# A change to a kernel

A Trainium2 kernel in raw Bass. Each change is traced through the code before it is run; then its result is given, and at the end why.

## The inputs

The reference program's inputs, by name, type and shape:

~~~text
L0_attn_base: bfloat16 [8, 512, 256]
L0_attn_Wq: bfloat16 [256, 256]
L0_attn_bq: bfloat16 [256]
L0_attn_Wk: bfloat16 [256, 256]
L0_attn_bk: bfloat16 [256]
L0_attn_Wv: bfloat16 [256, 256]
L0_attn_bv: bfloat16 [256]
L0_attn_Wo: bfloat16 [256, 256]
L0_attn_bo: bfloat16 [256]
L0_ffn_gate_w: float32 [8, 256]
L0_ffn_gate_b: float32 [8]
L0_ffn_w1: bfloat16 [8, 176, 256]
L0_ffn_w2: bfloat16 [8, 256, 176]
L0_ffn_w3: bfloat16 [8, 176, 256]
L0_ffn_sw1: bfloat16 [176, 256]
L0_ffn_sw2: bfloat16 [256, 176]
L0_ffn_sw3: bfloat16 [176, 256]
L1_attn_W_in: float32 [1280, 256]
L1_attn_W_dt: float32 [512, 128]
L1_attn_b_dt: float32 [512]
L1_attn_conv_w: float32 [512, 1, 4]
L1_attn_conv_b: float32 [512]
L1_attn_A_log: float32 [512, 16]
L1_attn_D_param: float32 [512]
L1_attn_W_out: float32 [256, 512]
L1_ffn_W_fc: float32 [1024, 256]
L1_ffn_W_proj: float32 [256, 1024]
~~~

## The kernel

This version passes the check below. Parts that the changes do not touch are left out, as marked.

~~~python
from contextlib import ExitStack
import concourse.bass as bass
from concourse import mybir
F32 = mybir.dt.float32
BF16 = mybir.dt.bfloat16
ALU = mybir.AluOpType
ACT = mybir.ActivationFunctionType
AX = mybir.AxisListType
P = 128
NBATCH = 8
T = 512
NT = T // P
D = 256
# ... lines 14 to 16 left out
NEXP = 8
INTER = 176
ROUTED = NEXP * INTER
HID = ROUTED + INTER
MCH = (HID + P - 1) // P
RCH = ROUTED // P
LASTM = HID - (MCH - 1) * P
# ... lines 24 to 29 stand in the diff
FF = 1024
FM = FF // P
GROUP = 64
PER = 64
EPER = 2 * PER
LPER = 3 * PER
BPER = 4 * PER
# ... lines 37 to 42 left out
class Seq:
    def __init__(self, n, reg=None, unit=PER):
        self.n, self.reg, self.par, self.unit = n, reg, n % 2, unit
    def count(self, per, c):
        if self.reg is None:
            return self.n * per + c
        return (self.reg if per == self.unit else self.reg * (per // self.unit)) + (self.n * per + c)
    def moved(self, by):
        return Seq(self.n + by, self.reg, self.unit)
def tile_at(s, n):
    return (s, n) if 0 <= n < PER else (s.moved(1), n - PER) if n >= PER else (s.moved(-1), n + PER)
def exists(s):
    return s.reg is not None or 0 <= s.n < NBATCH
def is_seq(s, n):
    return s.reg is None and s.n == n
def wait(eng, sem, value):
    if not (isinstance(value, int) and value <= 0):
        eng.wait_ge(sem, value)
def counted(eng, value):
    return value if isinstance(value, int) else eng.to_reg(value)
def rounds_norm(site, add=None):
# ... lines 64 to 72 left out
def rounds_norm_bf16(site, add=None):
# ... lines 74 to 85 left out
    for at, e, step in steps:
        out[at].append((e, step))
    return out
def early_rounds():
# ... lines 90 to 94 left out
    steps = [(0, "V", "v_bias"), (1, "V", "v_relu")]
# ... lines 96 to 115 left out
def late_rounds():
    steps = []
    for i in range(MCH):
        at, routed = 3 * i, i >= MCH - RCH
# ... lines 120 to 126 left out
    steps = [(0, "P", "dt"), (0, "P", "bm"), (0, "V", "x4_zero"), (1, "A", "dt_out"), (1, "V", "b_hi"), (1, "P", ("c", 0)),
             (2, "V", "b_rest"), (2, "A", ("c_out", 0)), (3, "V", "b_mid"), (3, "P", ("c", 1)), (3, "S", ("c_store", 0)),
             (4, "V", "b_lo"), (4, "A", ("c_out", 1)), (4, "P", ("c", 2)), (5, "P", "b_turn"), (5, "A", ("c_out", 2)),
             (5, "S", ("c_store", 1)), (6, "A", "b_turned"), (6, "S", ("c_store", 2)), (6, "P", "xs"),
             (7, "P", ("c", 3)), (7, "A", ("x4", 0)), (8, "A", ("c_out", 3)),
             (9, "S", ("c_store", 3)), (9, "A", ("x4", 1)), (9, "P", ("conv", 0)),
             (10, "P", ("conv", 1)), (11, "P", ("conv", 2)), (13, "P", ("conv", 3))]
    for i in range(CT):
        steps += [(10 + i + (i == 3), "A", ("x_tanh", i)), (11 + i + (i == 3), "A", ("x_one", i)),
                  (12 + i + (i == 3), "V", ("u", i))]
# ... lines 137 to 145 stand in the diff
    r = [[("V", ("gated_y", CT - 1))]]
    r += [[("P", ("wout", 0))], [("A", ("w_out", 0))], [("P", ("wout", 1))], [("A", ("w_out", 1))]]
    r += rounds_norm("w", "G") + rounds_norm("f")
    r += [[("P", ("f_turn", 0))], [("A", ("f_turned", 0))], [("P", ("f_turn", 1))], [("A", ("f_turned", 1))]]
    steps = []
    for i in range(FM):
        steps += [(2 * i, "P", ("fc", i)), (2 * i + 1, "A", ("relu", i)), (2 * i + 2, "A", ("square", i))]
# ... lines 153 to 177 left out
EARLY, LATE, BACK, QUANT, GATE = early_rounds(), late_rounds(), back_rounds(), quant_rounds(), gate_rounds()
# ... lines 179 to 197 left out
def place_of(rounds, step):
    return next(k for k, rnd in enumerate(rounds) if any(st == step for _, st in rnd))
def places(rounds):
    at = {}
    for r in rounds:
        for e, step in r:
# ... lines 204 to 213 left out
              ("wo", 0): ("pv_out", 1), ("wo", 1): ("wo_out", 0), "y_turn": ("wo_out", 1), "gate": "y_turned",
              "cw_turn": "gate_abs"}
# ... lines 216 to 221 stand in the diff
            return ctx.enter_context(nc.sbuf_tensor(name, shape, dt))
        def sem(name):
            return ctx.enter_context(nc.semaphore(name))
# ... lines 225 to 236 left out
        wout = sb("wout", [P, CT, D])
        fcT = sb("fcT", [P, KD, FF])
        pjT = sb("pjT", [P, FM, D])
        idf = sb("idf", [P, P])
# ... lines 241 to 254 stand in the diff
        x_in = sb("x_in", [P, NT, D], BF16)
        xn = sb("xn", [P, NT, D], BF16)
        xT = sb("xT", [P, KD, T], BF16)
        cwT = sb("cwT", [3 * NEXP, T], BF16)
        x1 = sb("x1", [P, 2, NT, D], BF16)
        x2 = sb("x2", [P, 2, NT, D], BF16)
# ... lines 261 to 267 stand in the diff
        state = sb("state", [P, NS, T])
        prod = sb("prod", [P, NP, T])
        arena_e, arena_l, arena_b = (sb(n, [P, words]) for n, words in (("arena_e", 3584), ("arena_l", 4608), ("arena_b", 6656)))
        def view(arena, at, shape, dt=F32):
            n = 1
            for s in shape:
                n *= s
            words = n if dt == F32 else n // 2
            v = arena[:, at:at + words]
            if dt != F32:
                v = v.bitcast(dt)
            if len(shape) == 1:
                return v
            names = "abcd"[:len(shape)]
            return v.rearrange(f"p ({' '.join(names)}) -> p {' '.join(names)}", **dict(zip(names[1:], shape[1:])))
# ... lines 283 to 295 left out
        gs = view(arena_l, 3328, [2, T])
        dtl = view(arena_l, 0, [T])
        bp = view(arena_l, 512, [NT, 2, 2, 64], BF16)
        br = view(arena_l, 1024, [NT, 64])
        d_q = view(arena_l, 512, [2, T])
        cs = view(arena_l, 1536, [2, T])
# ... lines 302 to 307 stand in the diff
        hf = view(arena_b, 2560, [FM, T])
        tn = view(arena_b, 2560, [NT, D])
        zs = view(arena_b, 4608, [CT, T])
        st_f = view(arena_b, 0, [2048])
# ... lines 312 to 317 stand in the diff
        mask = du[:, 0, 0:NST]
        sites = ["x", "a", "y", "m", "h", "w", "f", "o"]
# ... lines 320 to 332 left out
        g_ab, g_rl, g_t, g_l, g_q, g_c, g_s, g_sp, g_sc, g_bi, g_rk, cw = (
            sb(f"g{i}", [P, NT, NEXP]) for i in range(12))
# ... lines 335 to 342 stand in the diff
        def xb(i):
            return ps_x[:, i, :].bitcast(BF16)
        early = {e: sem(f"early_{n}_done") for e, n in zip("PAVG", ("pe", "act", "dve", "pool"))}
        late = {e: sem(f"late_{n}_done") for e, n in zip("PAVG", ("pe", "act", "dve", "pool"))}
        back = {e: sem(f"back_{n}_done") for e, n in zip("PAVG", ("pe", "act", "dve", "pool"))}
# ... lines 348 to 353 stand in the diff
        scanned = sem("scanned")
        multiplied = sem("multiplied")
        reduced = sem("reduced")
        y_taken = sem("y_taken")
        c_spread = [sem(f"c_spread{i}") for i in range(8)]
        w_ident = sem("w_ident")
        w_attn = sem("w_attn")
        w_gate = sem("w_gate")
# ... lines 362 to 367 stand in the diff
        ready_a = sem("ready_a")
        ready_out = sem("ready_out")
        ready_in = sem("ready_in")
        ready_taps = sem("ready_taps")
# ... lines 372 to 386 stand in the diff
        def e_done(e, step, ins):
            last_inc(EARLY_AT, e, step, ins, early, EPER)
# ... lines 389 to 408 left out
        def norm_apply(site, dst, src, scale):
            for t in range(NT):
                ins = nc.scalar.activation(dst(t), src(t), ACT.Identity, bias=sh[site][:, t:t + 1],
                                           scale=scale[:, t:t + 1])
# ... lines 413 to 429 left out
        def early_pe(eng, s, step):
# ... lines 431 to 433 left out
            if name == "x_turn":
                wait(eng, early["A"], s.count(EPER, 0))
# ... lines 436 to 439 left out
            elif name == "qk":
                if i == 0 and is_seq(s, 0):
                    eng.wait_ge(w_attn, 16 * ATTN_N)
# ... lines 443 to 489 left out
        def late_pe(eng, s, step):
            name, i = parts_of(step)
            if name == "up1" or name == "up3":
                c = (i + RCH) % MCH
                m = LASTM if c == MCH - 1 else P
                if i == 0 and name == "up1":
                    eng.wait_ge(early["A"], ea(s, "A", "y_turned"))
                    wait(eng, late["A"], s.count(LPER, 0))
                    wait(eng, late["V"], s.count(LPER, 0))
                    if is_seq(s, 0):
                        eng.wait_ge(w_moe, 16 * MOE_N)
                if i > 0:
                    eng.wait_ge(late["V"], la(s, "V", ("silu" if name == "up1" else "gated", i - 1)))
                w, bank = (w1, 0) if name == "up1" else (w3, 1)
# ... lines 504 to 523 left out
            elif name == "dt":
                if is_seq(s, 0):
                    eng.wait_ge(ready_in, 1)
# ... lines 527 to 566 left out
            elif name == "d":
                if i == 0 and is_seq(s, 0):
                    eng.wait_ge(w_ssm, 16 * SSM_N)
                if i < 3:
                    eng.wait_ge(late["V"], la(s, "V", ("u", i + 1)))
                else:
                    eng.wait_ge(late["A"], la(s, "A", ("d_abs", 0)))
                ins = nc.tensor.matmul(ps_x[:, D_BANK[i], :], wdt[:, i * P:(i + 1) * P], dtl, start=True, stop=True)
            l_done("P", step, ins)
        def back_pe(eng, s, step):
            name, i = parts_of(step)
            if name == "z":
                if i > 0:
                    eng.wait_ge(back["V"], bk(s, "V", ("z_silu", i - 1)))
                else:
                    wait(eng, back["A"], s.count(BPER, 0))
                    wait(eng, back["V"], s.count(BPER, 0))
# ... lines 584 to 586 left out
            elif name == "wout":
                if i == 0:
                    if is_seq(s, 0):
                        eng.wait_ge(ready_out, 1)
                    eng.wait_ge(back["V"], bk(s, "V", ("gated_y", CT - 1)))
# ... lines 592 to 618 left out
        def scan_pe(eng, at, j, part):
            s, n = tile_at(at, j + 1)
            if part == 1 and exists(s):
# ... lines 622 to 639 stand in the diff
            if name == "x_turned":
                eng.wait_ge(early["P"], ea(s, "P", "x_turn"))
                ins = nc.scalar.copy(xeT, xb(XE).rearrange("p (k t) -> p k t", k=KD))
            elif name == "qk_out":
                eng.wait_ge(early["P"], ea(s, "P", ("qk", i)))
                ins = nc.scalar.copy((qT, kT)[i % 2][:, i // 2, :], ps_x[:, XE, :])
# ... lines 646 to 666 left out
            elif name == "y_turned":
                eng.wait_ge(early["P"], ea(s, "P", "y_turn"))
                wait(eng, late["P"], s.count(LPER, LATE_AT["P"][("up3", MCH - 1)] - LPER))
# ... lines 670 to 681 left out
            elif name == "cw_turned":
                eng.wait_ge(early["P"], ea(s, "P", "cw_turn"))
                wait(eng, late["P"], s.count(LPER, LATE_AT["P"][("weigh", MCH - 1)] - LPER))
                ins = nc.scalar.copy(cwT[:], xb(XE)[0:3 * NEXP, 0:T])
            e_done("A", step, ins)
        def late_act(eng, s, step):
            name, i = parts_of(step)
            act = nc.scalar.activation
            if i == "apply":
                eng.wait_ge(late["V"], la(s, "V", (name, "shift")))
                ins = norm_apply(name, lambda t: xn[:, t, :],
                                 (lambda t: half_bank(t // 2, t)) if name == "m" else lambda t: x2[:, s.par, t, :], rs[name])
            elif name == "tanh":
                eng.wait_ge(late["P"], la(s, "P", ("up1", i)))
                if i == 0:
                    wait(eng, late["V"], s.count(LPER, 0))
                if i >= 2:
                    eng.wait_ge(late["V"], la(s, "V", ("gated", i - 2)))
                m = LASTM if (i + RCH) % MCH == MCH - 1 else P
                ins = act(gs[0:m, i % 2, :], ps_x[0:m, 0, :], ACT.Tanh, scale=0.5)
            elif name == "h_turned":
                eng.wait_ge(late["P"], la(s, "P", "h_turn"))
                wait(eng, back["P"], s.count(BPER, BACK_AT["P"][("z", CT - 1)] - 2 * BPER))
                ins = nc.scalar.copy(hT[:, s.par], xb(2).rearrange("p (k t) -> p k t", k=KD))
# ... lines 706 to 708 left out
            elif name == "b_turned":
                eng.wait_ge(late["P"], la(s, "P", "b_turn"))
                wait(eng, b_spread, s.count(PER, -PER))
                ins = nc.scalar.copy(b_rows[:, s.par], xb(0).rearrange("p (k t) -> p k t", k=2))
            elif name == "c_out":
                eng.wait_ge(late["P"], la(s, "P", ("c", i)))
                wait(eng, c_stored[i % 2], s.count(PER, 32 * (i // 2)))
# ... lines 716 to 723 left out
            elif name == "x_tanh":
                eng.wait_ge(late["P"], la(s, "P", ("conv", i)))
                if i == 0:
                    wait(eng, back["P"], s.count(BPER, BACK_AT["P"][("wout", 1)] - 2 * BPER))
                    if is_seq(s, 0):
                        eng.wait_ge(w_ssm, 16 * SSM_N)
                        eng.wait_ge(ready_in, 1)
                ins = act(u[:, s.par, i, :], ps_x[:, CONV_BANK[i], :], ACT.Tanh, bias=cbh[:, i:i + 1], scale=0.5)
            elif name == "x_one":
                eng.wait_ge(late["A"], la(s, "A", ("x_tanh", i)))
# ... lines 734 to 753 stand in the diff
            if i == "apply":
                eng.wait_ge(back["V"], bk(s, "V", (name, "shift")))
                if name == "f":
                    eng.wait_ge(back["G"], bk(s, "G", ("w", "add")))
# ... lines 758 to 762 left out
            elif name == "w_out":
                eng.wait_ge(back["P"], bk(s, "P", ("wout", i)))
                if i == 0:
                    wait(eng, back["G"], s.count(BPER, 0))
# ... lines 767 to 776 left out
            elif name == "p_out":
                eng.wait_ge(back["P"], bk(s, "P", ("gram", i)))
                ins = nc.scalar.copy(po[:, i, :], ps_x[:, XB, 0:D + P])
            b_done("A", step, ins)
# ... lines 781 to 794 stand in the diff
            src = {"x": x_in, "a": yo, "y": x1[:, s.par]}
            def own(prev):
                eng.wait_ge(early["V"], ea(s, "V", prev))
            if i == "stats":
                if name == "x":
                    eng.wait_ge(x_loaded, s.count(PER, PER))
# ... lines 801 to 814 left out
            elif i == "center":
                if name == "x":
                    wait(eng, early["P"], s.count(EPER, 0))
                for t in range(NT):
                    ins = ts(xe[:, t, :], src[name][:, t, :], mb[name][:, t:t + 1], None, ALU.subtract)
            elif i == "inverse":
                eng.wait_ge(early["G"], ea(s, "G", (name, "root")))
# ... lines 822 to 875 left out
            elif name == "gate_bias":
                eng.wait_ge(early["G"], ea(s, "G", "gate_root"))
# ... lines 878 to 910 left out
        def late_dve(eng, s, step):
            name, i = parts_of(step)
            ts, tt, stt = nc.vector.tensor_scalar, nc.vector.tensor_tensor, nc.vector.scalar_tensor_tensor
            src = {"m": lambda t: half_bank(t // 2, t), "h": lambda t: x2[:, s.par, t, :]}
            def own(prev):
                eng.wait_ge(late["V"], la(s, "V", prev))
# ... lines 917 to 932 left out
            elif i == "shift":
                eng.wait_ge(late["G"], la(s, "G", (name, "rstd")))
                ins = norm_shift(name, rs[name])
            elif i == "add":
                eng.wait_ge(late["A"], la(s, "A", ("m", "apply")))
                wait(eng, back["G"], s.count(BPER, BACK_AT["G"][("w", "add")] - 2 * BPER))
                ins = tt(x2[:, s.par], x1[:, s.par], xn[:], ALU.add)
            elif name in ("silu", "weighted", "gated"):
# ... lines 941 to 947 left out
                elif name == "weighted":
                    own(("silu", i))
                    eng.wait_ge(late["P"], la(s, "P", ("weigh", i)))
                    ins = tt(g, g, ps_x[:, 2, :], ALU.mult)
                else:
                    own(("silu" if shared else "weighted", i))
                    eng.wait_ge(late["P"], la(s, "P", ("up3", i)))
# ... lines 955 to 960 stand in the diff
                        ins = tt(hm[:, c, :], g, ps_x[:, 1, :], ALU.mult)
            elif name == "x4_zero":
                own(("m", "stats"))
# ... lines 964 to 975 left out
            elif name == "b_lo":
                own("b_mid")
                for t in range(NT):
                    ins = tt(b_part(2)[:, t], br[:, t, :].rearrange("p (a b n) -> p a b n", a=2, b=2),
                             b_part(1)[:, t], ALU.subtract)
            elif name == "u":
                eng.wait_ge(late["A"], la(s, "A", ("x_one", i)))
                ins = stt(u[:, s.par, i, :], ps_x[:, CONV_BANK[i], :], cb[:, i:i + 1], u[:, s.par, i, :],
# ... lines 984 to 997 stand in the diff
        def b_part(part):
            return bp[:, :, :, :, part * NST:(part + 1) * NST]
        def back_dve(eng, s, step):
            name, i = parts_of(step)
            ts, tt, stt = nc.vector.tensor_scalar, nc.vector.tensor_tensor, nc.vector.scalar_tensor_tensor
            src = {"w": lambda t: tn[:, t, :], "f": lambda t: x3[:, t, :], "o": lambda t: po[:, t, 0:D]}
            def own(prev):
                eng.wait_ge(back["V"], bk(s, "V", prev))
            if i == "stats":
                if name == "f":
                    eng.wait_ge(back["G"], bk(s, "G", ("w", "add")))
# ... lines 1009 to 1025 left out
            elif i == "shift":
                if name == "o":
                    own("o_scale")
                eng.wait_ge(back["G"], bk(s, "G", (name, "rstd")))
# ... lines 1030 to 1033 left out
            elif name == "gated_y":
                own(("z_silu", i))
                eng.wait_ge(y_taken, s.count(PER, NST * (i + 1)))
# ... lines 1037 to 1047 left out
            elif name == "o_r2":
                eng.wait_ge(back["G"], bk(s, "G", "rms"))
# ... lines 1050 to 1053 left out
            elif name == "o_scale":
                eng.wait_ge(back["G"], bk(s, "G", ("o", "rstd")))
# ... lines 1056 to 1061 left out
        def scan_dve(eng, at, j, part):
            s, n = tile_at(at, j - 1)
            if part == 0 and exists(s):
                eng.wait_ge(decayed, s.count(PER, n + 1))
                eng.wait_ge(driven, s.count(PER, n + 1))
                wait(eng, multiplied, s.count(PER, n + 1 - NS if n >= NS or s.par == 1 else n - 1))
                nc.vector.tensor_tensor_scan(state_of(s, n), decay[:, n % NDA, :], ps_b[:, n % NDB, :], 0.0,
# ... lines 1069 to 1079 stand in the diff
                ct = n // NST
                eng.wait_ge(reduced, s.count(PER, n + 1))
                nc.vector.scalar_tensor_tensor(u[:, s.par, ct, :], u[:, s.par, ct, :], dpar[:, ct:ct + 1], ps_y[:],
                                               ALU.mult, ALU.add).then_inc(y_taken, NST)
        def scan_pool(eng, at, j, part):
            s, n = tile_at(at, j - 2)
            if part == 0 and exists(s):
                eng.wait_ge(c_spread[n % 8], s.count(2 * PER, 16 * (n // 8 + 1)))
                wait(eng, reduced, s.count(PER, n + 1 - NP))
                eng.wait_ge(scanned, s.count(PER, n + 1))
                nc.gpsimd.tensor_tensor(prod[:, n % NP, :], state_of(s, n), c_all[:, c_slot(s, n), :],
                                        ALU.mult).then_inc(multiplied, 1)
        def early_pool(eng, s, step):
# ... lines 1093 to 1100 left out
            e_done("G", step, ins)
        def late_pool(eng, s, step):
            name, i = parts_of(step)
            tt = nc.gpsimd.tensor_tensor
            if i == "rstd":
                eng.wait_ge(late["V"], la(s, "V", (name, "eps")))
# ... lines 1107 to 1117 stand in the diff
            tt = nc.gpsimd.tensor_tensor
            if i == "rstd":
                eng.wait_ge(back["V"], bk(s, "V", (name, "eps")))
                ins = norm_rstd(name)
            elif name == "w":
                eng.wait_ge(back["A"], bk(s, "A", ("w", "apply")))
                wait(eng, out_stored, s.count(PER, 0))
# ... lines 1125 to 1135 left out
        def early_sync(eng, s, step):
            if s.reg is None and s.n == NBATCH - 1:
                return
# ... lines 1139 to 1145 stand in the diff
            eng.dma_start(c_rows[s.par, i], cs[:, i % 2, :]).then_inc(c_stored[i % 2], 32)
        def back_sync(eng, s, step):
            eng.wait_ge(back["G"], bk(s, "G", ("o", "add")))
            eng.dma_start(seq_rows(out, s), x3).then_inc(out_stored, PER)
# ... lines 1150 to 1155 stand in the diff
                    continue
                last = n - NC
                if n < NC and s.par == 0:
                    last = max(k for k in range(PER) if c_slot(s.moved(-1), k) == n) - PER
                stored = counted(eng, s.count(PER, PER)) if n == 0 else None
                used = counted(eng, s.count(PER, last + 1))
                if n == 0:
# ... lines 1163 to 1174 stand in the diff
            def own(prev):
                eng.wait_ge(quant["V"], QUANT_AT["V"][(prev, w)])
            if name == "load":
# ... lines 1178 to 1184 left out
                eng.dma_start(dst, src).then_inc(quant["S"], 16)
                return
            if name == "cast":
                eng.wait_ge(quant["S"], 16 * (w + 1))
                ins = nc.vector.tensor_copy(st_b, st_f)
            elif name == "abs":
                own("cast")
# ... lines 1192 to 1210 stand in the diff
            elif name == "minus":
                own("plus")
                if w == 1:
                    eng.wait_ge(quant["P"], 2)
                ins = tt(groups(st_q), groups(st_b), spread32(qnth), ALU.is_lt)
# ... lines 1216 to 1221 left out
            elif name == "turn":
                eng.wait_ge(quant["V"], QUANT_AT["V"][("scale", w // 2)])
# ... lines 1224 to 1260 left out
        def alone(e, eng, fns, chain, extra=None):
# ... lines 1262 to 1271 left out
        def iteration(e, eng, fns, s, first=False):
# ... lines 1273 to 1285 left out
        def program(e, eng, scan_fn, early_fn, late_fn, back_fn, unit=PER, extra=None):
# ... lines 1287 to 1303 left out
        def _(sp):
            sp.dma_start(x_in[:], seq_rows(base, Seq(0))).then_inc(x_loaded, PER)
            kp = lambda a: a.rearrange("(k p) n -> p k n", p=P)
            col = lambda a: a.rearrange("(t p) -> p t", p=P)
            with nc.allow_non_contiguous_dma("small columns"):
                sp.dma_start(idf[:], ident).then_inc(w_ident, 16)
                for dst, src in ((wq[:], kp(wqT)), (wk[:], kp(wkT)), (bqk[:, 0, :], col(bq)), (bqk[:, 1, :], col(b_k)),
                                 (wv[:], kp(wvT)), (bvo[:, 0, :], bv.rearrange("(o d) -> o d", o=1).broadcast_to([P, D])),
# ... lines 1312 to 1330 stand in the diff
        def _(pe):
            def extra(k):
                if k == place_of(EARLY, "wo_bias"):
                    pe.wait_ge(ready_taps, 1)
                    for ct in range(CT):
                        ins = nc.tensor.transpose(ps_x[:, 0, ct * P:(ct + 1) * P],
                                                  taps[:, ct].rearrange("p s h r -> p (s h r)"), idf[:])
                    ins.then_inc(taps_turned, 1)
            program("P", pe, scan_pe, early_pe, late_pe, back_pe, extra=extra)
        @block.scalar
# ... lines 1341 to 1352 stand in the diff
            program("G", pool, scan_pool, early_pool, late_pool, back_pool)
        @block.vector
        def _(dve):
# ... lines 1356 to 1360 left out
            ts, tt, copy = nc.vector.tensor_scalar, nc.vector.tensor_tensor, nc.vector.tensor_copy
# ... lines 1362 to 1364 left out
            begin = place_of(EARLY, ("x", "divide"))
            def prepare(at):
                if at == place_of(EARLY, ("x", "stats")):
                    dve.wait_ge(w_ident, 16)
                    copy(idb[:], idf[:]).then_inc(ready_ident, 1)
                elif at == begin:
# ... lines 1371 to 1377 stand in the diff
                elif at in (begin + 3, begin + 4):
                    k = at - begin - 3
                    link(tt(win_r[:, k, :], win_f[:, k, :], win[:, k, 0, :], ALU.subtract))
                elif at == begin + 5:
                    for k in range(KD):
                        last = copy(win[:, k, 1, :], win_r[:, k, :])
                    link(last)
                elif at in (begin + 6, begin + 7):
                    k = at - begin - 6
                    link(tt(win[:, k, 2, :], win_r[:, k, :], win[:, k, 1, :], ALU.subtract))
# ... lines 1388 to 1400 stand in the diff
                    nc.vector.memset(delta[:, 0, :], 0.0)
                    link(nc.vector.tensor_reduce(mask, idf[:].rearrange("p (b r) -> p r b", r=NST), AX.X, ALU.add))
                    for ct in range(CT):
                        for tap in range(TAPS):
                            last = ts(taps[:, ct, tap, ct % 2, :], mask, cw4[:, ct, tap:tap + 1], None, ALU.mult)
                    last.then_inc(ready_taps, 1)
                elif at == begin + 15:
                    ts(dpar[:], dpar[:], 0.5, None, ALU.mult)
                    flat = wout[:].rearrange("p c d -> p (c d)")
                    ts(flat, flat, 0.5, None, ALU.mult).then_inc(ready_out, 1)
            program("V", dve, scan_dve, early_dve, late_dve, back_dve, extra=prepare)
def kernel(**inputs):
# ... lines 1413 to 1418 left out
    rows = np.arange(3 * NEXP)[:, None] % NEXP
    sel_e = (0.5 * (np.arange(ROUTED)[None, :] // INTER == rows)).astype(bf)
    r = np.arange(P)
    one = ((r % 64 % NST)[:, None] == np.arange(NST)[None, :]) & (r % 64 < 3 * NST)[:, None]
    sel_n = np.repeat((0.5 * one).astype(bf), P, axis=1)
# ... lines 1424 to 1446 left out
~~~

## The check

Each version is built for the chip and then run in the instruction-level simulator with its race detector on. The run must end, and the outputs must be finite and agree with the reference within bounds. A version can fail by a data race, a semaphore race, a deadlock, NaN or inf, wrong values, a read of memory that it has not written, or a refusal by the build. The simulator fills memory that was never written with NaN and refuses most reads of bytes that still belong to an earlier tile.

## Change 1, to the kernel above

~~~diff
--- before.py
+++ after.py
@@ -24,6 +24,9 @@
 DIN = 512
 CT = DIN // P
 NST = 16
+QN = 4
+QC = P // QN
+QG = QC // NST
 NXB = 4
 Y_LAG = 5
 TAPS = 4
@@ -137,9 +140,9 @@
     d0 = (14, 15, 17, 18)
     for i in range(CT):
         k = d0[i]
-        steps += [(k, "P", ("d", i)), (k + 1, "A", ("d_abs", i)), (k + 2, "A", ("d_exp", i)), (k + 3, "A", ("d_log", i)),
-                  (k + 5, "V", ("d_sum", i)), (k + 3, "V", ("d_round", i)), (k + 4, "V", ("d_fix", i)),
-                  (k + 6, "G", ("delta", i)), (k + 7, "G", ("du", i))]
+        steps += [(k, "P", ("d", i)), (k + 1, "A", ("d_abs", i)), (k + 2, "A", ("d_exp", i)), (k + 5, "A", ("d_log", i)),
+                  (k + 6, "V", ("d_sum", i)), (k + 3, "V", ("d_round", i)), (k + 4, "V", ("d_fix", i)),
+                  (k + 7, "G", ("delta", i)), (k + 8, "G", ("du", i)), (k + 10, "S", ("d_store", i))]
     r += placed_at(*steps)
     return r
 def back_rounds():
@@ -216,6 +219,7 @@
 def sandwich(nc, base, wqT, bq, wkT, b_k, wvT, bv, woT, bo, gateT, gate_b, w1T, w3T, w2T, winT, wdtT, b_dt,
              conv_w, conv_b, a_log, d_param, woutT, w_fc, w_proj, ident, tri, sel_e, sel_n, out):
     c_rows = nc.dram_tensor("c_rows", [2, CT, P, T], F32).ap()
+    d_rows = nc.dram_tensor("d_rows", [2, CT, 2, P, T], F32).ap()
     ctx = ExitStack()
     with ctx:
         def sb(name, shape, dt=F32):
@@ -241,14 +245,15 @@
         idb = sb("idb", [P, P], BF16)
         triu = sb("triu", [P, NEXP, NEXP])
         sel_cw = sb("sel_cw", [3 * NEXP, ROUTED], BF16)
-        sel_b = sb("sel_b", [P, NST, 1], BF16)
+        sel_b = sb("sel_b", [P, 1, NST, 1], BF16)
+        sel_s = sb("sel_s", [P, QN, P], BF16)
         b2 = sb("b2", [P, CT])
         cw4 = sb("cw4", [P, CT, TAPS])
         cb = sb("cb", [P, CT])
         cbh = sb("cbh", [P, CT])
         wconv = sb("wconv", [P, DIN])
-        a_neg = sb("a_neg", [P, CT, NST])
-        a_in = sb("a_in", [P, CT, NST])
+        a_neg = sb("a_neg", [P, CT * QN, QN])
+        sel_y = sb("sel_y", [P, QC])
         dpar = sb("dpar", [P, CT])
         half = sb("half", [P, NT * NEXP])
         mhalf = sb("mhalf", [P, NT])
@@ -261,7 +266,8 @@
         hT = sb("hT", [P, 2, KD, T], BF16)
         b_rows = sb("b_rows", [P, 2, 2, T], BF16)
         u = sb("u", [P, 2, CT, T])
-        delta, du = (sb(n, [P, CT + 1, T]) for n in ("delta", "du"))
+        delta, du = (sb(n, [P, QN, T]) for n in ("delta", "du"))
+        d_r = sb("d_r", [P, 2, T])
         NC, NDA, NDB, NS, NP = 5, 4, 2, 3, 4
         c_all = sb("c_all", [P, NC, T])
         decay = sb("decay", [P, NDA, T])
@@ -302,6 +308,10 @@
         x4 = view(arena_l, 2560, [2, T])
         def d_t(i):
             return view(arena_l, 3584 + T * i if i < 2 else 2560 + T * (i - 2), [T])
+        def d_f(i):
+            return d_q[:, i, :] if i < 2 else d_t(i - 2)
+        def d_raw(i):
+            return d_r[:, i, :] if i < 2 else cs[:, i - 2, :]
         x3 = view(arena_b, 0, [NT, D])
         x3T = view(arena_b, 1024, [KD, T])
         po = view(arena_b, 1024, [NT, D + P])
@@ -312,6 +322,8 @@
         st_b = view(arena_b, 2048, [2048], BF16)
         st_a = view(arena_b, 3072, [2048], BF16)
         st_q = view(arena_b, 4096, [2048], BF16)
+        qsum, qthr, qnth = (view(arena_b, 5120 + 32 * i, [32]) for i in range(3))
+        qms, qsc = (view(arena_b, 5216 + 16 * i, [32], BF16) for i in range(2))
         win_f = c_all[:].rearrange("p a t -> p (a t)").rearrange("p (k n) -> p k n", k=KD)
         win_r = u[:].rearrange("p a b t -> p (a b t)")[:, 0:KD * WCOLS].rearrange("p (k n) -> p k n", k=KD)
         taps = delta[:, 0, :].rearrange("p (c s h r) -> p c s h r", c=CT, s=TAPS, h=2)
@@ -335,8 +347,6 @@
         cwr = sb("cwr", [P, NT, NEXP])
         cwp = sb("cwp", [P, NT, 3 * NEXP], BF16)
         rms_s, rms_e, rms_r, r2, o_v, o_s = (sb(f"rm{i}", [P, NT]) for i in range(6))
-        qsum, qthr, qnth = (sb(f"q{i}", [P, 32]) for i in range(3))
-        qms, qsc = (sb(f"qb{i}", [P, 32], BF16) for i in range(2))
         ps_b = ctx.enter_context(nc.psum_tensor("ps_b", [P, 2, T], F32))
         ps_y = ctx.enter_context(nc.psum_tensor("ps_y", [P, T], F32))
         ps_x = ctx.enter_context(nc.psum_tensor("ps_x", [P, 5, T], F32))
@@ -348,6 +358,8 @@
         x_loaded = sem("x_loaded")
         c_stored = [sem(f"c_stored{i}") for i in range(2)]
         out_stored = sem("out_stored")
+        d_stored = [sem(f"d_stored{i}") for i in range(2)]
+        d_spread = [sem(f"d_spread{i}") for i in range(QN)]
         b_spread = sem("b_spread")
         driven = sem("driven")
         decayed = sem("decayed")
@@ -362,6 +374,7 @@
         w_moe = sem("w_moe")
         w_ssm = sem("w_ssm")
         w_in = sem("w_in")
+        w_a = sem("w_a")
         prep_link = sem("prep_link")
         ready_ident = sem("ready_ident")
         ready_gate = sem("ready_gate")
@@ -372,15 +385,15 @@
         taps_turned = sem("taps_turned")
         ready_conv = sem("ready_conv")
         quant = {e: sem(f"quant_{n}_done") for e, n in zip("PAVS", ("pe", "act", "dve", "dma"))}
-        ATTN_N, GATE_N, MOE_N, SSM_N = 8, 5, 4, 5
+        ATTN_N, GATE_N, MOE_N, SSM_N = 8, 5, 4, 7
         def ea(s, e, step):
             return s.count(EPER, EARLY_AT[e][step])
         def la(s, e, step):
             return s.count(LPER, LATE_AT[e][step])
         def bk(s, e, step):
             return s.count(BPER, BACK_AT[e][step])
-        def slot(s, ct):
-            return ct if ct < CT - 1 else CT - 1 + s.par
+        def parts(n):
+            return n // NST, n % NST // QN, n % QN
         def last_inc(at, e, step, ins, sems, per):
             n = len(at[e])
             ins.then_inc(sems[e], per - n + 1 if at[e][step] == n else 1)
@@ -622,18 +635,20 @@
                 if n == 0:
                     eng.wait_ge(late["A"], la(s, "A", "b_turned"))
                 wait(eng, scanned, s.count(PER, n + 1 - NDB))
-                ct, st = n // NST, n % NST
+                ct, part_n, q = parts(n)
                 lo = 64 * (ct % 2)
-                nc.tensor.matmul(ps_b[:, n % NDB, :], sel_b[lo:lo + 48, st, :].broadcast_to([48, P]),
+                nc.tensor.matmul(ps_b[:, n % NDB, :], sel_s[lo:lo + 48, part_n, :],
                                  b_rows[lo:lo + 48, s.par, ct // 2, :], start=True, stop=True).then_inc(b_spread, 1)
             s, n = tile_at(at, j - 3)
-            if part == 2 and exists(s) and n % NST > 0:
-                for n in [n - 1, n] if n % NST == 1 else [n]:
-                    if n % NST == 0:
-                        wait(eng, y_taken, s.count(PER, n))
-                    eng.wait_ge(multiplied, s.count(PER, n + 1))
-                    nc.tensor.matmul(ps_y[:], idf[:], prod[:, n % NP, :], start=(n % NST == 0),
-                                     stop=(n % NST == NST - 1)).then_inc(reduced, 1)
+            if part == 2 and exists(s) and n % QN == QN - 1:
+                ct, part_n, q = parts(n)
+                if part_n == 0:
+                    wait(eng, y_taken, s.count(PER, NST * ct))
+                eng.wait_ge(multiplied, s.count(PER, n + 1))
+                for q in range(QN):
+                    ins = nc.tensor.matmul(ps_y[q * QC:(q + 1) * QC, :], sel_y[:], prod[:, (n - QN + 1 + q) % NP, :],
+                                           start=(part_n == 0), stop=(part_n == QN - 1))
+                ins.then_inc(reduced, QN)
         def early_act(eng, s, step):
             name, i = parts_of(step)
             act = nc.scalar.activation
@@ -734,20 +749,21 @@
                 ins = act(u[:, s.par, i, :], u[:, s.par, i, :], ACT.Identity, bias=1.0)
             elif name == "d_abs":
                 eng.wait_ge(late["P"], la(s, "P", ("d", i)))
-                free_slot(eng, s, i)
+                for k in range(2):
+                    if i < 2:
+                        wait(eng, d_stored[k], s.count(PER, 0))
+                    elif i == 2:
+                        eng.wait_ge(c_stored[k], s.count(PER, PER))
                 bank = D_BANK[i]
                 act(d_t(i), ps_x[:, bank, :], ACT.Abs, bias=b2[:, i:i + 1])
-                ins = act(delta[:, slot(s, i), :], ps_x[:, bank, :], ACT.Relu, bias=b2[:, i:i + 1])
+                ins = act(d_raw(i), ps_x[:, bank, :], ACT.Relu, bias=b2[:, i:i + 1])
             elif name == "d_exp":
                 eng.wait_ge(late["A"], la(s, "A", ("d_abs", i)))
                 ins = act(d_t(i), d_t(i), ACT.Exp, scale=-1.0)
             elif name == "d_log":
-                eng.wait_ge(late["A"], la(s, "A", ("d_exp", i)))
-                ins = act(du[:, slot(s, i), :], d_t(i), ACT.Ln, bias=1.0)
+                eng.wait_ge(late["V"], la(s, "V", ("d_fix", i)))
+                ins = act(d_t(i), d_t(i), ACT.Ln, bias=1.0)
             l_done("A", step, ins)
-        def free_slot(eng, s, ct):
-            back_by = 1 if ct < CT - 1 else 2
-            wait(eng, y_taken, s.count(PER, NST * (ct + 1) - back_by * PER))
         def back_act(eng, s, step):
             name, i = parts_of(step)
             act = nc.scalar.activation
@@ -781,14 +797,14 @@
         def scan_act(eng, at, j, part):
             s, n = tile_at(at, j + 1)
             if part == 0 and exists(s):
-                ct, st = n // NST, n % NST
-                if st == 0:
-                    eng.wait_ge(late["G"], la(s, "G", ("delta", ct)))
+                ct, part_n, q = parts(n)
+                if part_n == 0:
+                    eng.wait_ge(d_spread[q], s.count(4 * PER, 64 * (ct + 1)))
                 if n == 0 and is_seq(s, 0):
-                    eng.wait_ge(ready_in, 1)
+                    eng.wait_ge(ready_a, 2)
                 wait(eng, scanned, s.count(PER, n - NDA + 1))
-                nc.scalar.activation(decay[:, n % NDA, :], delta[:, slot(s, ct), :], ACT.Exp,
-                                     scale=a_neg[:, ct, st:st + 1]).then_inc(decayed, 1)
+                nc.scalar.activation(decay[:, n % NDA, :], delta[:, q, :], ACT.Exp,
+                                     scale=a_neg[:, ct * QN + q, part_n:part_n + 1]).then_inc(decayed, 1)
         def early_dve(eng, s, step):
             name, i = parts_of(step)
             ts, tt, stt = nc.vector.tensor_scalar, nc.vector.tensor_tensor, nc.vector.scalar_tensor_tensor
@@ -955,6 +971,7 @@
                     if i == 0:
                         for k in range(2):
                             wait(eng, c_stored[k], s.count(PER, 0))
+                            wait(eng, d_stored[k], s.count(PER, 0))
                     if shared:
                         ins = stt(hm[0:m, c, :], g, 0.5, ps_x[0:m, 1, :], ALU.mult, ALU.mult)
                     else:
@@ -984,14 +1001,16 @@
                           ALU.add, ALU.mult)
             elif name == "d_round":
                 eng.wait_ge(late["A"], la(s, "A", ("d_exp", i)))
-                ins = ts(d_q[:, i % 2, :], d_t(i), 1.0, -1.0, ALU.add, ALU.add)
+                if i >= 2:
+                    own(("d_sum", i - 2))
+                ins = ts(d_f(i), d_t(i), 1.0, -1.0, ALU.add, ALU.add)
             elif name == "d_fix":
                 own(("d_round", i))
-                ins = tt(d_q[:, i % 2, :], d_t(i), d_q[:, i % 2, :], ALU.subtract)
+                ins = tt(d_f(i), d_t(i), d_f(i), ALU.subtract)
             elif name == "d_sum":
                 own(("d_fix", i))
                 eng.wait_ge(late["A"], la(s, "A", ("d_log", i)))
-                ins = tt(du[:, slot(s, i), :], du[:, slot(s, i), :], d_q[:, i % 2, :], ALU.add)
+                ins = tt(d_f(i), d_t(i), d_f(i), ALU.add)
             l_done("V", step, ins)
         def b_psum():
             return ps_x[:, 1, 0:NT * 64].rearrange("p (t a b n) -> p t a b n", t=NT, a=2, b=2)
@@ -1069,11 +1088,11 @@
                                              ALU.mult, ALU.add).then_inc(scanned, 1)
             s, n = tile_at(at, j)
             if part == 1 and exists(s):
-                ct = n // NST
-                if n % NST == 0:
-                    eng.wait_ge(late["G"], la(s, "G", ("du", ct)))
+                ct, part_n, q = parts(n)
+                if part_n == 0:
+                    eng.wait_ge(d_spread[q], s.count(4 * PER, 64 * (ct + 1)))
                 eng.wait_ge(b_spread, s.count(PER, n + 1))
-                nc.vector.tensor_tensor(ps_b[:, n % NDB, :], du[:, slot(s, ct), :], ps_b[:, n % NDB, :],
+                nc.vector.tensor_tensor(ps_b[:, n % NDB, :], du[:, q, :], ps_b[:, n % NDB, :],
                                         ALU.mult).then_inc(driven, 1)
             s, n = tile_at(at, j - Y_LAG)
             if part == 1 and exists(s) and n % NST == NST - 1:
@@ -1107,11 +1126,11 @@
                 ins = norm_rstd(name)
             elif name == "delta":
                 eng.wait_ge(late["V"], la(s, "V", ("d_sum", i)))
-                ins = tt(delta[:, slot(s, i), :], du[:, slot(s, i), :], delta[:, slot(s, i), :], ALU.add)
+                ins = tt(d_raw(i), d_f(i), d_raw(i), ALU.add)
             elif name == "du":
                 eng.wait_ge(late["G"], la(s, "G", ("delta", i)))
                 eng.wait_ge(late["V"], la(s, "V", ("u", i)))
-                ins = tt(du[:, slot(s, i), :], delta[:, slot(s, i), :], u[:, s.par, i, :], ALU.mult)
+                ins = tt(d_f(i), d_raw(i), u[:, s.par, i, :], ALU.mult)
             l_done("G", step, ins)
         def back_pool(eng, s, step):
             name, i = parts_of(step)
@@ -1139,7 +1158,12 @@
             eng.wait_ge(early["V"], ea(s, "V", "gate_rank"))
             eng.dma_start(x_in[:], seq_rows(base, s.moved(1))).then_inc(x_loaded, PER)
         def late_sync(eng, s, step):
-            i = step[1]
+            name, i = step
+            if name == "d_store":
+                eng.wait_ge(late["G"], la(s, "G", ("du", i)))
+                eng.dma_start(d_rows[s.par, i, 0], d_raw(i)).then_inc(d_stored[i % 2], 16)
+                eng.dma_start(d_rows[s.par, i, 1], d_f(i)).then_inc(d_stored[i % 2], 16)
+                return
             eng.wait_ge(late["A"], la(s, "A", ("c_out", i)))
             if i == 0:
                 wait(eng, multiplied, s.count(PER, -PER))
@@ -1150,6 +1174,21 @@
         def scan_sync(eng, at, j, part):
             if part > 0:
                 return
+            for n in range(-QN, 0) if j == -1 else [j] if j % NST >= NST - QN else []:
+                q = n % QN
+                s, to = tile_at(at, n + QN)
+                if not exists(s):
+                    continue
+                ct = to // NST
+                stored = counted(eng, s.count(PER, 32 * (ct // 2 + 1)))
+                used = counted(eng, s.count(PER, to - QN + 1))
+                eng.wait_ge(d_stored[ct % 2], stored)
+                wait(eng, driven, used)
+                for kind, rep in enumerate((delta, du)):
+                    rows = d_rows[s.par, ct, kind].rearrange("(q g o c) t -> q g o c t", q=QN, g=QG, o=1)[q]
+                    for g in range(QG):
+                        eng.dma_start(rep[64 * g:64 * (g + 1), q, :],
+                                      rows[g].broadcast_to([QN, NST, T])).then_inc(d_spread[q], 16)
             for ahead in range(1, NC) if j == -1 else [NC - 1]:
                 s, n = tile_at(at, j + ahead)
                 if not exists(s):
@@ -1163,12 +1202,13 @@
                     for k in range(2):
                         eng.wait_ge(c_stored[k], stored)
                 wait(eng, multiplied, used)
-                rows = c_rows[s.par, n // NST].rearrange("(g n o) t -> n g o t", g=8, o=1)[n % NST]
+                ct, part_n, q = parts(n)
+                rows = c_rows[s.par, ct].rearrange("(q g n o) t -> q n g o t", q=QN, n=QN, o=1)[q, part_n]
                 eng.dma_start(c_all[:, c_slot(s, n), :], rows.broadcast_to([8, NST, T])).then_inc(c_spread[n % 8], 16)
         def groups(v):
             return v.rearrange("p (g n) -> p g n", n=GROUP)
         def spread32(v):
-            return v[:].rearrange("p (g o) -> p g o", o=1).broadcast_to([P, 32, GROUP])
+            return v.rearrange("p (g o) -> p g o", o=1).broadcast_to([P, 32, GROUP])
         def quant_step(e, eng, step):
             name, w = step
             ts, tt = nc.vector.tensor_scalar, nc.vector.tensor_tensor
@@ -1192,19 +1232,19 @@
                 ins = nc.vector.scalar_tensor_tensor(st_a, st_b, -1.0, st_b, ALU.mult, ALU.max)
             elif name == "sum":
                 own("abs")
-                ins = nc.vector.tensor_reduce(qsum[:], groups(st_a), AX.X, ALU.add)
+                ins = nc.vector.tensor_reduce(qsum, groups(st_a), AX.X, ALU.add)
             elif name == "mean":
                 own("sum")
-                ins = ts(qms[:], qsum[:], 1.0 / GROUP, None, ALU.mult)
+                ins = ts(qms, qsum, 1.0 / GROUP, None, ALU.mult)
             elif name == "clip":
                 own("mean")
-                ins = ts(qsc[:], qms[:], 1e-8, None, ALU.max)
+                ins = ts(qsc, qms, 1e-8, None, ALU.max)
             elif name == "above":
                 own("clip")
-                ins = ts(qthr[:], qsc[:], 257.0 / 512.0, None, ALU.mult)
+                ins = ts(qthr, qsc, 257.0 / 512.0, None, ALU.mult)
             elif name == "below":
                 own("above")
-                ins = ts(qnth[:], qsc[:], -257.0 / 512.0, None, ALU.mult)
+                ins = ts(qnth, qsc, -257.0 / 512.0, None, ALU.mult)
             elif name == "plus":
                 own("below")
                 ins = tt(groups(st_a), groups(st_b), spread32(qthr), ALU.is_gt)
@@ -1312,19 +1352,26 @@
                                  (wo[:], kp(woT)), (bvo[:, 1, :], bo.rearrange("(o d) -> o d", o=1).broadcast_to([P, D]))):
                     sp.dma_start(dst, src).then_inc(w_attn, 16)
                 sp.dma_start(win_f, kp(winT)).then_inc(w_in, 16)
-                sp.dma_start(a_in[:], a_log.rearrange("(t p) n -> p t n", p=P)).then_inc(w_in, 16)
                 sp.dma_start(b2[:], col(b_dt)).then_inc(w_in, 16)
                 for dst, src in ((wg_f[:], kp(gateT)), (gb[:], gate_b.rearrange("(o d) -> o d", o=1).broadcast_to([P, NEXP])),
                                  (triu[:].rearrange("p a b -> p (a b)"), tri.broadcast_to([P, NEXP * NEXP])),
-                                 (sel_cw[:], sel_e), (sel_b[:], sel_n.rearrange("p (a b) -> p a b", b=P)[:, :, 0:1])):
+                                 (sel_cw[:], sel_e), (sel_b[:, 0], sel_n.rearrange("p (a b) -> p a b", b=P)[:, :, 0:1])):
                     sp.dma_start(dst, src).then_inc(w_gate, 16)
                 for dst, src in ((wdt[:], wdtT), (cw4[:], conv_w.rearrange("(t p) k -> p t k", p=P)), (cb[:], col(conv_b)),
-                                 (dpar[:], col(d_param)), (wout[:], woutT.rearrange("(t p) d -> p t d", p=P))):
+                                 (dpar[:], col(d_param)), (wout[:], woutT.rearrange("(t p) d -> p t d", p=P)),
+                                 *((sel_y[64 * g:64 * (g + 1), :],
+                                    ident[NST * g:NST * (g + 1), 0:QC].rearrange("(o c) m -> o c m", o=1)
+                                    .broadcast_to([QN, NST, QC])) for g in range(QG))):
                     sp.dma_start(dst, src).then_inc(w_ssm, 16)
                 for dst, src in ((w1[:], kp(w1T)), (w3[:], kp(w3T)),
                                  (w2[:, 0:MCH - 1, :], w2T[0:(MCH - 1) * P, :].rearrange("(m p) d -> p m d", p=P)),
                                  (w2[0:LASTM, MCH - 1, :], w2T[(MCH - 1) * P:, :])):
                     sp.dma_start(dst, src).then_inc(w_moe, 16)
+                for g in range(QG):
+                    for k in range(QN):
+                        at = 64 * g + NST * k
+                        sp.dma_start(a_neg[at:at + NST], a_log.rearrange("(b g c) (s n) -> g s c b n", g=QG, c=NST, s=QN)[g, k]
+                                     ).then_inc(w_a, 16)
             program("S", sp, scan_sync, early_sync, late_sync, back_sync, unit=1)
             sp.wait_ge(out_stored, PER * NBATCH)
         @block.tensor
@@ -1341,12 +1388,15 @@
         def _(act):
             nc.scalar.preload_act_table_set("exp_and_others")
             def extra(k):
-                if k == place_of(EARLY, "x_turned"):
-                    act.wait_ge(w_in, 48)
-                    nc.scalar.activation(a_in[:], a_in[:], ACT.Exp).then_inc(ready_a, 1)
-                elif k == place_of(EARLY, "wo_relu"):
+                if k == place_of(EARLY, "wo_relu"):
                     act.wait_ge(taps_turned, 1)
                     nc.scalar.copy(wconv[:], ps_x[:, 0, :]).then_inc(ready_conv, 1)
+                elif k == place_of(EARLY, ("a", "stats")):
+                    act.wait_ge(w_a, 16 * QG * QN)
+                    nc.scalar.activation(a_neg[:], a_neg[:], ACT.Exp).then_inc(ready_a, 1)
+                elif k == place_of(EARLY, ("a", "aggr")):
+                    act.wait_ge(ready_a, 1)
+                    nc.scalar.activation(a_neg[:], a_neg[:], ACT.Copy, scale=-1.0).then_inc(ready_a, 1)
             program("A", act, scan_act, early_act, late_act, back_act, extra=extra)
         @block.gpsimd
         def _(pool):
@@ -1371,7 +1421,7 @@
                     dve.wait_ge(w_attn, 16 * ATTN_N)
                     link(copy(bqk_f[:], bqk[:]))
                 elif at == begin + 2:
-                    dve.wait_ge(w_in, 48)
+                    dve.wait_ge(w_in, 32)
                     for k in range(KD):
                         last = copy(win[:, k, 0, :], win_f[:, k, :])
                     link(last)
@@ -1388,13 +1438,14 @@
                 elif at == begin + 9:
                     dve.wait_ge(w_gate, 16 * GATE_N)
                     link(copy(wg[:, :, 0, :], wg_f[:]))
+                    for k in range(QN):
+                        copy(sel_s[:, k, :].rearrange("p (g s c) -> p g s c", g=QG, s=QN),
+                             sel_b[:, :, k::QN, :].broadcast_to([P, QG, QN, NST]))
                     link(tt(wg_r[:], wg_f[:], wg[:, :, 0, :], ALU.subtract))
                     link(copy(wg[:, :, 1, :], wg_r[:]))
                     tt(wg[:, :, 2, :], wg_r[:], wg[:, :, 1, :], ALU.subtract).then_inc(ready_gate, 1)
                 elif at == begin + 11:
-                    dve.wait_ge(ready_a, 1)
                     dve.wait_ge(w_ssm, 16 * SSM_N)
-                    ts(a_neg[:], a_in[:], -1.0, None, ALU.mult)
                     ts(cbh[:], cb[:], 0.5, None, ALU.mult)
                     ts(b2[:], b2[:], 2.0, None, ALU.mult).then_inc(ready_in, 1)
                 elif at == begin + 13:
~~~

### Trace

1. The diff, in order:
   - Constants: QN=4, QC=32, QG=2.
   - Late steps: d_log, d_sum, delta and du move, and d_store (S) is added at k+10.
   - Memory: DRAM d_rows; SBUF sel_s, sel_y, a_neg, sel_b, delta/du (5 slots to 4) and d_r; views d_f and d_raw; q* moved into arena_b.
   - Semaphores: d_stored[2], d_spread[4], w_a; SSM_N 5 to 7.
   - scan_pe: sel_s drive, and four quadrant matmuls into ps_y.
   - late_act: d_abs waits, and d_log in place. scan_act reads delta[:, q].
   - DVE: gated waits, d_round/d_fix/d_sum, drive by du[:, q]. Pool: delta and du written to d_raw/d_f.
   - SP: d_store, refill DMAs, c_rows order, weight loads.
   - ACT extras make a_neg; DVE prepare builds sel_s.

2. Index mapping. A refill partition is 64g+16s+c and holds channel 32q+16g+c. a_neg at [64g+16s+c, 4ct+q, n] takes state 4s+n. sel_s slice k takes states k::4, with shape [P,2,4,16], 128 columns. The C row is 32q+4g'+n with g'=4g+s, hence head 2q+g and state 4s+n. The three agree, so the values are consistent.

3. Space. delta and du lose 4096 bytes and d_r adds 4096. sel_s adds 1024, sel_y 128, a_neg/a_in lose 256, and the q tiles lose 512. Growth is about 384 bytes plus padding, which is small. The q views occupy words 5120 to 5247 of arena_b, inside 6656.

4. PSUM. Is `ps_y[q * QC:(q + 1) * QC, :]` with `start=(part_n == 0)` safe four times in one bank? Each output is exactly one 32-partition quadrant. The Trainium skill's PSUM page says that the clear covers bank × written quadrants, so the four groups are independent. All K=128 rows are used, so this is column tiling only. Closed.

5. Counts on reduced. PE raises it by 4 after tiles 3, 7, 11 and 15. Pool tile 4 waits for reduced 1 and passes at 4. Its prod slot 0 was read by that group. DVE at n=15 waits for 16, which equals 4×4. Tile 3 needs multiplied 4, and no cycle forms, since Pool tiles 0 to 3 wait for nothing above 0.

6. a_neg. Eight DMAs give w_a 128, and ACT waits `16 * QG * QN` = 128. The exp raises ready_a to 1, the Copy waits for 1 and raises it to 2, and scan_act waits for 2. sel_y needs w_ssm 112: five plus two loads equals SSM_N=7. w_in now has two loads and waits 32. Everything is written before it is read.

7. d views. d_round(2) writes d_t(2-2)=d_t(0) in round 20. d_sum(0), the last reader, is also in round 20, listed earlier, and `own(("d_sum", i - 2))` is waited. For i=3 it is d_t(1), round 21 against d_sum(1) in round 21. Both close.

8. d_stored counts. Each d_store issues two DMAs of 16, so ct 0 takes d_stored[0] to 32 and ct 2 to 64. ct 1 and ct 3 do the same on d_stored[1]. The reader waits `s.count(PER, 32 * (ct // 2 + 1))`, which is 32 for ct 0 and 64 for ct 2. Totals agree with PER=64.

9. Can ct 2's store be in flight while ct 0's is waited on? d_store(2) on SP waits only for Pool du(2). du(2) waits on delta(2) and u(2). delta(2) needs d_sum(2), then d_log(2), and d_abs(2). d_abs for i == 2 waits c_stored, not d_stored; for i<2 it waits d_stored at `s.count(PER, 0)`, the previous sequence. d_raw(0)=d_r[0] and d_raw(2)=cs[0] are distinct buffers, as are d_q[0] and d_t(0), so no buffer reuse brings a wait either. Nothing requires store 0 to finish before store 2 is issued.

10. For sequence 0 the refill at `j == -1` has to=0..3 and ct=0, and waits d_stored[0] at 32. The start-up driver is left out, but late work for sequence 0 has to supply the tiles, and its four stores stand in one chain. If they have been issued, the possible increments on d_stored[0] are 16+16 from ct 0 and 16+16 from ct 2. The value 32 can be made from one of each. The Trainium skill's DMA page says that completion is not FIFO per issuing engine and that two DMAs in flight sharing one semaphore let such a wait pass early. By contrast c_out(i) waits `c_stored[i % 2]` at 32*(i//2) before the next store, and the c reader waits the full PER. The new semaphores lack both protections.

11. Refill of delta against decay. At j=12 SP waits driven 13 and then writes delta[:, 0]. DVE drives tile 12 in part 1 of j=12, after the scan of tile 11, which waited decayed 12. Decay of tile 12 needs decayed 13, which is first waited on at j=13. So the ACT read of delta[:, 0] for tile 12 has no printed edge before the refill. Other ACT-dependent steps may order some trips, but none printed is tied to it. This is a possible data race, later than step 10.

12. The store's source. d_f(2)=d_t(0) covers arena_l words 3584 to 4095, and gs[0] covers 3328 to 3839. ACT tanh(0) of the next sequence waits PE up1 and late V, not d_stored. The new d_stored wait sits on DVE at gated(0), after tanh(0). This is a second possible data race, one sequence later.

13. The d_spread semaphores. Four DMAs of 16 give 64 per ct, and each refill waits for the driven tile that consumed the previous 64, so this one is sound.

14. Weighing. Mapping, PSUM groups, counts and space hold. The earliest fault is the d_stored wait at 32 with ct 2's increments on the same semaphore, at the first refill of the first sequence. The delta refill and the gs overlap come later as data races and remain the rival outcome. The forecast is a semaphore race.

Verdict before the run: it fails with a semaphore race (chance of passing: 8 in 100).

### Result

The version failed with a semaphore race.

~~~text
SemaphoreRace: SP (I-116) waits for semaphore $116 d_stored0 >= 32, which can be met by SP (I-102) (incremented it to 16), SP (I-103) (incremented it to 32) and also by SP (I-110) (incremented it to 48), SP (I-111) (incremented it to 64): on hardware the wait may pass after either.
~~~

## Trying a fix

Steps 8 to 10 already found this fault. I-102 and I-103 are ct 0's stores raising `d_stored0` to 16 and 32; I-110 and I-111 are ct 2's, to 48 and 64, none held behind I-116. One semaphore per ct, counted in full, also mends ct 1 and 3. Steps 11 and 12 get `decayed` and `tanh` waits.

~~~diff
--- before.py
+++ after.py
@@ -359,5 +359,5 @@
         c_stored = [sem(f"c_stored{i}") for i in range(2)]
         out_stored = sem("out_stored")
-        d_stored = [sem(f"d_stored{i}") for i in range(2)]
+        d_stored = [sem(f"d_stored{i}") for i in range(CT)]
         d_spread = [sem(f"d_spread{i}") for i in range(QN)]
         b_spread = sem("b_spread")
@@ -711,4 +711,6 @@
                 if i == 0:
                     wait(eng, late["V"], s.count(LPER, 0))
+                    for k in range(CT):
+                        wait(eng, d_stored[k], s.count(PER, 0))
                 if i >= 2:
                     eng.wait_ge(late["V"], la(s, "V", ("gated", i - 2)))
@@ -1162,6 +1164,6 @@
             if name == "d_store":
                 eng.wait_ge(late["G"], la(s, "G", ("du", i)))
-                eng.dma_start(d_rows[s.par, i, 0], d_raw(i)).then_inc(d_stored[i % 2], 16)
-                eng.dma_start(d_rows[s.par, i, 1], d_f(i)).then_inc(d_stored[i % 2], 16)
+                eng.dma_start(d_rows[s.par, i, 0], d_raw(i)).then_inc(d_stored[i], 32)
+                eng.dma_start(d_rows[s.par, i, 1], d_f(i)).then_inc(d_stored[i], 32)
                 return
             eng.wait_ge(late["A"], la(s, "A", ("c_out", i)))
@@ -1181,8 +1183,9 @@
                     continue
                 ct = to // NST
-                stored = counted(eng, s.count(PER, 32 * (ct // 2 + 1)))
+                stored = counted(eng, s.count(PER, PER))
                 used = counted(eng, s.count(PER, to - QN + 1))
-                eng.wait_ge(d_stored[ct % 2], stored)
+                eng.wait_ge(d_stored[ct], stored)
                 wait(eng, driven, used)
+                wait(eng, decayed, used)
                 for kind, rep in enumerate((delta, du)):
                     rows = d_rows[s.par, ct, kind].rearrange("(q g o c) t -> q g o c t", q=QN, g=QG, o=1)[q]
~~~

Each semaphore now receives 32 + 32 = PER per sequence, and every reader needs both increments. The next sequence's stores follow `tanh` 0, which waits for all four, so their increments come after the counted ones. The refill waits for a decay issued one trip earlier, so no cycle is visible. Two more semaphores should fit. The left-out start-up and loop order, and a further fault hidden behind the first, remain the risk. Chance of passing: 77 in 100.

The patched version passed the check.

The run confirms that the patched version is clean of races in the simulator; it was not run on a chip. The patch cures the fault. No run tested the `decayed` or `tanh` waits alone. They give up the overlap of a refill with the decay that still reads its slot, and of `tanh` 0 with unfinished stores. The older `d_stored` waits in `d_abs` and at the first gated step now look redundant.

## Why change 1 failed

The rule that decides it: where DMAs share a semaphore, as here, an increment that a wait did not count is safe only if it is ordered after the wait or after the counted increments. The Trainium skill's DMA page adds that completion is not FIFO per issuing engine. Before the change, `delta` and `du` stayed in SBUF, and the scan steps that read them waited on `late["G"]`, raised by Pool's own instructions.

A chip could be harmed too: the refill could read stale `d_rows` into `delta` and `du`. The skill page reports such stale reads on trn2; this kernel was not run on a chip.

The trace in hindsight. Step 10, prepared by steps 8 and 9, decided it, and the message bears it out. It rested on the left-out start-up driver when it took the stores of ct 0 and ct 2 as issued before the first refill; the message lists both pairs as able to meet that wait.

The races of steps 11 and 12 were not reached by the failing run. The patched version adds a wait against each: at j=12 the refill waits for `decayed` 13, and `tanh` at i == 0 waits on all four `d_stored` before `gs` is written. No run had the first fault mended without them, so both races stay likely, not shown.

To carry over. When a change adds DMAs that share a semaphore, list every increment that can be in flight at each wait. An increment that the wait does not count is safe if it is ordered after the wait, or after the increments that the wait counts; otherwise give it a semaphore of its own or count it in full.
